# Rescheduling of the attention phase: opening load order, FFN weight streaming moved to the scalar queue, the third transpose chunk moved earlier, and high-part rounding on Pool

A Trainium2 kernel in raw Bass, reviewed for correctness before it was run.

## The reference

~~~python
import numpy as np
import jax
import jax.numpy as jnp
def _softmax(x, axis=-1):
    return jax.nn.softmax(x, axis=axis)
def _gelu(x):
    return jax.nn.gelu(x, approximate=True)
def _silu(x):
    return jax.nn.silu(x)
def _sigmoid(x):
    return jax.nn.sigmoid(x)
def _layernorm(x, axis=-1, eps=1e-05):
    m = jnp.mean(x, axis=axis, keepdims=True)
    v = jnp.var(x, axis=axis, keepdims=True)
    return (x - m) / jnp.sqrt(v + eps)
def _scatter_add(tgt, idx, src, axis=0):
    return tgt.at[idx].add(src)
def _segment_sum(src, seg, n):
    return jax.ops.segment_sum(src, seg, n)
kernel_name = 'mk_seq_postln_d1_jaxref_r4_b1f5cf'
def setup_inputs(seed: int=0):
    np.random.seed(seed)
    _w = jnp.asarray
    def _L0_attn_setup():
        import jax, jax.numpy as jnp
        import numpy as np
        B, SQ, HIDDEN = (2, 512, 512)
        HEADS, GROUPS, KVC = (16, 4, 128)
        HPG = HEADS // GROUPS
        LAYER_INDEX = 1
        SCALE = KVC ** (-0.5)
        key = jax.random.key(seed)
        k1, k2, k3, k4 = jax.random.split(key, 4)
        return {'x': jax.random.normal(k1, (B, SQ, HIDDEN), jnp.float32), 'w_q': jax.random.normal(k2, (HIDDEN, HEADS * KVC), jnp.float32) * 0.02, 'w_kv': jax.random.normal(k3, (HIDDEN, 2 * GROUPS * KVC), jnp.float32) * 0.02, 'w_dense': jax.random.normal(k4, (HEADS * KVC, HIDDEN), jnp.float32) * 0.02}
    _L0_attn_in = _L0_attn_setup()
    def _L0_ffn_setup():
        import jax, jax.numpy as jnp
        import numpy as np
        D_MODEL = 512
        D_EXPERT = 2048
        EPS = 1e-08
        def ternary_quant(w):
            scale = jnp.mean(jnp.abs(w)) + EPS
            q = jnp.clip(jnp.round(w / scale), -1.0, 1.0) * scale
            return w + jax.lax.stop_gradient(q - w)
        key = jax.random.key(seed)
        k_x, k_up, k_gate, k_down = jax.random.split(key, 4)
        std_in = 1.0 / np.sqrt(D_MODEL)
        std_exp = 1.0 / np.sqrt(D_EXPERT)
        return {'x': jax.random.normal(k_x, (4, 512, D_MODEL), dtype=jnp.float32), 'W_up': jax.random.normal(k_up, (D_EXPERT, D_MODEL), dtype=jnp.float32) * std_in, 'W_gate': jax.random.normal(k_gate, (D_EXPERT, D_MODEL), dtype=jnp.float32) * std_in, 'W_down': jax.random.normal(k_down, (D_MODEL, D_EXPERT), dtype=jnp.float32) * std_exp}
    _L0_ffn_in = _L0_ffn_setup()
    _d = {'L0_attn_x': _L0_attn_in['x'], 'L0_attn_w_q': _L0_attn_in['w_q'], 'L0_attn_w_kv': _L0_attn_in['w_kv'], 'L0_attn_w_dense': _L0_attn_in['w_dense'], 'L0_ffn_W_up': _L0_ffn_in['W_up'], 'L0_ffn_W_gate': _L0_ffn_in['W_gate'], 'L0_ffn_W_down': _L0_ffn_in['W_down']}
    _x0 = _d['L0_attn_x']
    _d['L0_attn_x'] = jax.random.normal(jax.random.fold_in(jax.random.key(seed), 1), (4, 512, 512), dtype=_x0.dtype)
    del _x0
    return _d
def reference(L0_attn_x, L0_attn_w_q, L0_attn_w_kv, L0_attn_w_dense, L0_ffn_W_up, L0_ffn_W_gate, L0_ffn_W_down):
    def _L0_attn_ref(x, w_q, w_kv, w_dense):
        import jax, jax.numpy as jnp
        import numpy as np
        B, SQ, HIDDEN = (2, 512, 512)
        HEADS, GROUPS, KVC = (16, 4, 128)
        HPG = HEADS // GROUPS
        LAYER_INDEX = 1
        SCALE = KVC ** (-0.5)
        b, sq, _ = x.shape
        sk = sq
        q = jnp.einsum('bsh,he->bse', x, w_q).reshape(b, sq, GROUPS, HPG, KVC)
        kv = jnp.einsum('bsh,he->bse', x, w_kv)
        k, v = jnp.split(kv, 2, axis=-1)
        k = k.reshape(b, sk, GROUPS, KVC)
        v = v.reshape(b, sk, GROUPS, KVC)
        scores = jnp.einsum('bqgpd,bkgd->bgqpk', q, k) * (SCALE / LAYER_INDEX)
        scores = scores.astype(jnp.float32) * LAYER_INDEX
        causal = jnp.arange(sq)[:, None] >= jnp.arange(sk)[None, :]
        scores = jnp.where(causal[None, None, :, None, :], scores, -jnp.inf)
        probs = jax.nn.softmax(scores, axis=-1).astype(x.dtype)
        ctx = jnp.einsum('bgqpk,bkgd->bqgpd', probs, v).reshape(b, sq, HEADS * KVC)
        return jnp.einsum('bse,eh->bsh', ctx, w_dense)
    def _L0_ffn_ref(x, W_up, W_gate, W_down):
        import jax, jax.numpy as jnp
        import numpy as np
        D_MODEL = 512
        D_EXPERT = 2048
        EPS = 1e-08
        def ternary_quant(w):
            scale = jnp.mean(jnp.abs(w)) + EPS
            q = jnp.clip(jnp.round(w / scale), -1.0, 1.0) * scale
            return w + jax.lax.stop_gradient(q - w)
        wu = ternary_quant(W_up)
        wg = ternary_quant(W_gate)
        wd = ternary_quant(W_down)
        up = jnp.einsum('bsd,ed->bse', x, wu)
        gate = jnp.einsum('bsd,ed->bse', x, wg)
        hidden = jax.nn.silu(up) * gate
        return jnp.einsum('bse,de->bsd', hidden, wd)
    x = L0_attn_x
    x = _layernorm(x + _L0_attn_ref(x, L0_attn_w_q, L0_attn_w_kv, L0_attn_w_dense), axis=-1)
    x = _layernorm(x + _L0_ffn_ref(x, L0_ffn_W_up, L0_ffn_W_gate, L0_ffn_W_down), axis=-1)
    return x
_drawn_inputs = setup_inputs
def setup_inputs(seed=0):
    import zlib
    import numpy as np
    out = dict(_drawn_inputs(seed))
    spreads = {}
    factors = {'L0_attn_w_q': 6.013}
    for name, (base, spread) in spreads.items():
        noise = np.random.default_rng([zlib.crc32(name.encode()), seed]).standard_normal(out[name].shape)
        drawn = base * np.exp(spread * noise) if base else spread * noise
        out[name] = jnp.asarray(drawn.astype(out[name].dtype))
    for name, factor in factors.items():
        out[name] = (out[name] * factor).astype(out[name].dtype)
    return out
~~~

## The kernel before

This version passed the check below.

Parts that the change does not touch are left out, as marked.

~~~python
from contextlib import ExitStack
import concourse.bass as bass
from concourse import mybir
F32 = mybir.dt.float32
F32R = mybir.dt.float32r
ALU = mybir.AluOpType
ACT = mybir.ActivationFunctionType
P = 128
B = 4
S = 512
D = 512
KT = D // P
G = 4
HPG = 4
DH = 128
E = 2048
C = 4
ET = E // C // P
QT = S // P
N = B * HPG
SCALE = DH ** -0.5
LN_EPS = 1e-5
QUANT_EPS = 1e-8
NEG = -3.0e38
TILE_ORDER = (0, 2, 1, 3)
S_PSUM = {0: 0, 2: 128, 1: 512, 3: 1024}
S_SBUF = {0: 0, 2: 128, 1: 512, 3: 768}
PW = 1280
PT_AT = {0: 0, 1: 512, 3: 896, 2: 1024}
PT_CHUNKS = (((0,), 0, 512), ((1, 3), 512, 512), ((2,), 1024, 256))
RAW = 5
FRAW = 4
def layer(nc, x, x_t, w_q, w_k, w_v, w_dense, w_up, w_gate, w_down, out):
    with ExitStack() as ctx:
        def sb(name, shape, dt=F32):
            return ctx.enter_context(nc.sbuf_tensor(name, shape, dt))
        def sem(name):
            return ctx.enter_context(nc.semaphore(name))
# ... lines 39 to 81 left out
        ps = ctx.enter_context(nc.psum_tensor("ps", [P, 8, 512], F32))
        flat = ps[:, :, :].rearrange("p a b -> p (a b)")
        PT_BANKS, Q_BANK, CTX_BANK, OUT_BANK = (3, 4, 3), 5, 6, 7
        UP_BANK, GATE_BANK, DOWN_BANK, LN_BANK = 0, 2, 6, 4
# ... lines 86 to 148 left out
        up_ready = sem("up_ready")
        gate_ready = sem("gate_ready")
        down_ready = sem("down_ready")
        silu_done = sem("silu_done")
        hid_done = sem("hid_done")
        hid_hi = sem("hid_hi")
        hid_split = sem("hid_split")
        down_added = sem("down_added")
        stored = sem("stored")
        first = ([("x", 0, 0), ("k", 0, 0), ("x", 0, 1), ("q", 0, 0), ("x", 0, 2), ("x", 0, 3), ("v", 0, 0)]
                 + [("q", 0, h) for h in (1, 2, 3)] + [("x", b, k) for b in (1, 2, 3) for k in range(KT)])
        current = [("d", 0, h) for h in range(HPG)]
        ahead = [("k", 1, 0), ("q", 1, 0), ("v", 1, 0), ("q", 1, 1), ("q", 1, 2), ("q", 1, 3)]
        PER_G = len(current) + len(ahead)
        assert PER_G % RAW == 0
        N_FIRST = len(first)
        slot_of = {}
        landed_at = {}
        for m, piece in enumerate(first):
            slot_of["first", piece] = m % RAW
            landed_at["first", piece] = 16 * (m // RAW + 1)
        for m, piece in enumerate(current + ahead):
            slot_of["loop", piece] = (N_FIRST + m) % RAW
            landed_at["loop", piece] = 16 * ((N_FIRST + m) // RAW + 1)
        PER_SLOT = 16 * (PER_G // RAW)
        on_vector = ([("x", 0, k) for k in range(KT)] + [("k", 0, 0), ("q", 0, 0), ("v", 0, 0), ("q", 0, 1)])
        on_vector.sort(key=first.index)
        on_pool_x = [p for p in first if p[0] == "x" and p not in on_vector]
        on_pool_w = [p for p in first if p[0] != "x" and p not in on_vector]
        NW_FIRST = len(on_pool_w)
        def parts(piece):
            kind, i, j = piece
            at = slice(i * S, (i + 1) * S)
            return {"x": lambda: (xt_hi[:, j, at], xt_lo[:, j, at]),
                    "k": lambda: (wk_hi[:], wk_lo[:]), "v": lambda: (wv_hi[:], wv_lo[:]),
                    "q": lambda: (wa_hi[:, j, :], wa_lo[:, j, :]),
                    "d": lambda: (wd_hi[:, j, :], wd_lo[:, j, :])}[kind]()
        def source(piece, g):
            kind, ahead_by, j = piece
            if kind == "x":
                return x_t[ahead_by, j]
            at = g if ahead_by == 0 else nc.s_assert_within(g + 1, 1, G - 1, skip_runtime_bounds_check_because="the branch holds it below the last")
            return {"k": w_k, "v": w_v}[kind][at] if kind in "kv" else {"q": w_q, "d": w_dense}[kind][at, j]
        START = 5
        block = ctx.enter_context(nc.Block())
        @block.sync
        def _(sp):
            def release(piece):
                if piece in on_vector:
                    sp.wait_ge(first_split, on_vector.index(piece) + 1)
                elif piece in on_pool_x:
                    sp.wait_ge(x_split_pool, on_pool_x.index(piece) + 1)
                else:
                    sp.wait_ge(w_split, on_pool_w.index(piece) + 1)
            for m, piece in enumerate(first):
                if m >= RAW:
                    release(first[m - RAW])
                sp.dma_start(raw[:, m % RAW, :], source(piece, 0)).then_inc(raw_landed[m % RAW], 16)
                if m == 12:
                    for b in range(B):
                        sp.dma_start(resid[:, b * QT:(b + 1) * QT, :], x_nat[b]).then_inc(resid_loaded, 16)
            for piece in first[-RAW:]:
                release(piece)
            with sp.Fori(0, G) as g:
                def load(m):
                    piece = (current + ahead)[m]
                    s = slot_of["loop", piece]
                    if m >= RAW:
                        sp.wait_ge(w_split, g * PER_G + NW_FIRST + m - RAW + 1)
                    sp.dma_start(raw[:, s, :], source(piece, g)).then_inc(raw_landed[s], 16)
                def load_ffn(n):
                    which, et = divmod(n, ET)
                    s = n % FRAW
                    if n >= FRAW:
                        sp.wait_ge(abs_done, START + g * 3 * ET + n - FRAW + 1)
                    sp.dma_start(fraw[:, s, :], (w_up, w_gate, w_down)[which][g, et]).then_inc(fraw_landed[s], 16)
                sp.wait_ge(w_split, g * PER_G + NW_FIRST)
                sp.wait_ge(abs_done, START + g * 3 * ET)
                for m in range(4):
                    load(m)
                for n in range(3 * ET):
                    load_ffn(n)
                    with_next = {5: (4,), 6: (5,), 7: (6,), 8: (7,), 9: (8,)}
                    if n in with_next:
                        with sp.If(g < G - 1):
                            for m in with_next[n]:
                                load(m)
                with sp.If(g < G - 1):
                    load(9)
            sp.wait_ge(abs_done, START + G * 3 * ET)
            order0 = [(w, et) for et in range(ET) for w in (0, 1)]
            for m, (w, et) in enumerate(order0):
                if m >= FRAW:
                    sp.wait_ge(tern_done, m - FRAW + 1)
                sp.dma_start(fraw[:, m % FRAW, :], (w_up, w_gate)[w][0, et]).then_inc(fraw_landed[m % FRAW], 16)
            with sp.Fori(0, C) as c:
                for m in range(3 * ET):
                    if m < ET:
                        sp.wait_ge(tern_done, c * 3 * ET + 2 * ET + m - FRAW + 1)
                        sp.dma_start(fraw[:, m % FRAW, :], w_down[c, m]).then_inc(fraw_landed[m % FRAW], 16)
                with sp.If(c < C - 1):
                    for m, (w, et) in enumerate(order0):
                        m += ET
                        sp.wait_ge(tern_done, c * 3 * ET + 2 * ET + m - FRAW + 1)
                        sp.dma_start(fraw[:, m % FRAW, :], (w_up, w_gate)[w][nc.s_assert_within(c + 1, 1, C - 1, skip_runtime_bounds_check_because="the branch holds it below the last"), et]).then_inc(
                            fraw_landed[m % FRAW], 16)
            for b in range(B):
                sp.wait_ge(ln_done, B * QT + (b + 1) * QT)
                sp.dma_start(out_nat[b], resid[:, b * QT:(b + 1) * QT, :]).then_inc(stored, 16)
            sp.wait_ge(stored, 16 * B)
        @block.gpsimd
        def _(pool):
            nc.gpsimd.memset(mask[:], 0.0).then_inc(zeroed, 1)
            nc.gpsimd.memset(ident[:], 0.0).then_inc(zeroed, 1)
            nc.gpsimd.memset(ones[:], 1.0).then_inc(consts, 1)
            nc.gpsimd.memset(power[:], -0.5).then_inc(consts, 1)
            nc.gpsimd.memset(abs_tot[:], 0.0).then_inc(consts, 1)
            pool.wait_ge(zeroed, 2)
            nc.gpsimd.affine_select(out=mask[:, S - P:S], in_=mask[:, S - P:S], compare_op=ALU.is_ge, fill=NEG,
                                    base=0, pattern=[[-1, P]], channel_multiplier=1).then_inc(consts, 1)
            nc.gpsimd.affine_select(out=ident[:], in_=ident[:], compare_op=ALU.not_equal, fill=1.0,
                                    base=0, pattern=[[-1, P]], channel_multiplier=1).then_inc(consts, 1)
            def wait_apart():
                pool.sem_inc(pool_passed, 1)
            pool.sem_inc(wk_split, 1)
            pool.sem_inc(wv_split, 1)
            pool.sem_inc(wq_split, 2)
            def weight(piece, phase, base_landed, n_hi):
                s = slot_of[phase, piece]
                pool.wait_ge(raw_landed[s], base_landed + landed_at[phase, piece])
                hi, lo = parts(piece)
                done = {"k": wk_split, "v": wv_split, "q": wq_split, "d": wd_split}[piece[0]]
                wait_apart()
                nc.gpsimd.tensor_copy(hi, raw[:, s, :]).then_inc(w_hi_done, 1)
                pool.wait_ge(w_hi_done, n_hi)
                nc.gpsimd.tensor_tensor(lo, raw[:, s, :], hi.bitcast(F32), ALU.subtract).then_inc(w_split, 1)
                pool.wait_ge(w_split, n_hi)
                pool.sem_inc(done, 1)
            for m, piece in enumerate(on_pool_w):
                weight(piece, "first", 0, m + 1)
            for m, piece in enumerate(on_pool_x):
                s = slot_of["first", piece]
                pool.wait_ge(raw_landed[s], landed_at["first", piece])
                hi, lo = parts(piece)
                nc.gpsimd.tensor_copy(hi, raw[:, s, :]).then_inc(x_hi_pool, 1)
                pool.wait_ge(x_hi_pool, m + 1)
                nc.gpsimd.tensor_tensor(lo, raw[:, s, :], hi.bitcast(F32), ALU.subtract).then_inc(x_split_pool, 1)
            with pool.Fori(0, G) as g:
                for n in range(N):
                    if n in (2, 3):
                        pool.wait_ge(out_ready, START + g * N)
                        for m in (2 * (n - 2), 2 * (n - 2) + 1):
                            weight(current[m], "loop", g * PER_SLOT, g * PER_G + NW_FIRST + m + 1)
                    when = {12: (0, 1), 13: (2, 3), 14: (4,), 15: (5,)}
                    if n in when:
                        with pool.If(g < G - 1):
                            for m in when[n]:
                                kind, _, j = ahead[m]
                                if kind == "k":
                                    pool.wait_ge(k_ready, g * B + B)
                                elif kind == "v":
                                    pool.wait_ge(vt_ready, g * B + B)
# ... lines 311 to 313 left out
            def one_over_std(batches):
                pool.wait_ge(stats_done, batches + 1)
                nc.gpsimd.tensor_scalar(std[:], mv[:, :, 1], LN_EPS, None, ALU.add).then_inc(std_done, 1)
                pool.wait_ge(std_done, batches + 1)
                nc.gpsimd.tensor_tensor(rstd[:], std[:], power[:], ALU.pow).then_inc(rstd_done, 1)
            for batches in range(2 * B):
                one_over_std(batches)
        @block.scalar
        def _(act):
# ... lines 323 to 325 left out
            for m, piece in enumerate(on_vector):
                s = slot_of["first", piece]
                act.wait_ge(raw_landed[s], landed_at["first", piece])
                copy(parts(piece)[0], raw[:, s, :]).then_inc(first_hi, 1)
            act.wait_ge(k_ready, 1)
            copy(kt_hi[:], ps[:, OUT_BANK, :]).then_inc(k_hi, 1)
            act.wait_ge(q_ready, 1)
            copy(qt_hi[:], ps[:, Q_BANK, :]).then_inc(q_hi, 1)
            def pt_evacuate(head, chunk):
                _, at, w = PT_CHUNKS[chunk]
                act.wait_ge(pt_ready, START + head * 3 - 2 + chunk)
                copy(pt_hi[:, at:at + w], ps[:, PT_BANKS[chunk], 0:w]).then_inc(pt_hi_done, 1)
            def ctx_evacuate(head, b, h):
                act.wait_ge(ctx_ready, START + head)
                copy(mid_hi[:, b % 2, h, :], ps[:, CTX_BANK, :]).then_inc(ctx_hi, 1)
            def next_q(g, n):
                act.wait_ge(q_ready, g * N + n + 2)
                copy(qt_hi[:], ps[:, Q_BANK, :]).then_inc(q_hi, 1)
            def next_k(g, b):
                act.wait_ge(k_ready, g * B + b + 2)
                copy(kt_hi[:], ps[:, OUT_BANK, :]).then_inc(k_hi, 1)
            with act.Fori(0, G) as g:
                for n in range(N):
                    b, h = divmod(n, HPG)
                    before = (b, h - 1) if h else ((b - 1) % B, HPG - 1)
                    if n:
                        pt_evacuate(g * N + n, 0)
                        pt_evacuate(g * N + n, 1)
                    else:
                        with act.If(g > 0):
                            pt_evacuate(g * N + n, 0)
                            pt_evacuate(g * N + n, 1)
                    act.wait_ge(negmax_done, g * N + n + 1)
                    for i in TILE_ORDER:
                        t = probs[:, n % 2, S_SBUF[i]:S_SBUF[i] + P * (i + 1)]
                        nc.scalar.activation(t, t, ACT.Exp, bias=negmax[:, n % 2, i:i + 1], scale=SCALE,
                                             accum_out=rowsum[:, n % 2, i:i + 1]).then_inc(exp_done, 1)
                    if n < N - 1:
                        next_q(g, n)
                    else:
                        with act.If(g < G - 1):
                            next_q(g, n)
                    if n:
                        pt_evacuate(g * N + n, 2)
                    else:
                        with act.If(g > 0):
                            pt_evacuate(g * N + n, 2)
                    if h == 3:
                        if b < B - 1:
                            next_k(g, b)
                        else:
                            with act.If(g < G - 1):
                                next_k(g, b)
                    if h == 0:
                        act.wait_ge(vt_ready, g * B + b + 1)
                        copy(vt[:], ps[:, OUT_BANK, :]).then_inc(vt_copied, 1)
                    if n:
                        ctx_evacuate(g * N + n, *before)
                    else:
                        with act.If(g > 0):
                            ctx_evacuate(g * N + n, *before)
                    if h == 0:
                        act.wait_ge(v_ready, g * B + b + 1)
                        copy(v_hi[:], ps[:, OUT_BANK, :]).then_inc(v_hi_done, 1)
                    if n < 3 * ET:
                        which, et = divmod(n, ET)
                        s = n % FRAW
                        act.wait_ge(fraw_landed[s], g * 16 * (3 * ET // FRAW) + 16 * (n // FRAW + 1))
                        act.wait_ge(abs_added, START + g)
                        nc.scalar.activation(fraw[:, s, :], fraw[:, s, :], ACT.Abs,
                                             accum_out=abs_part[:, which, et:et + 1]).then_inc(abs_done, 1)
            for chunk in range(3):
                pt_evacuate(G * N, chunk)
            ctx_evacuate(G * N, B - 1, HPG - 1)
            def x1_transposed(b):
                for k in range(KT):
                    act.wait_ge(x1t_ready, b * KT + k + 1)
                    copy(xt_hi[:, k, b * S:(b + 1) * S], ps[:, LN_BANK + k % 2, :]).then_inc(x1t_hi, 1)
            x1_transposed(0)
            with act.Fori(0, C) as c:
                for u in range(N):
                    b, et = divmod(u, ET)
                    act.wait_ge(up_ready, c * N + u + 1)
                    if u >= 2:
                        act.wait_ge(hid_done, START + c * N + u - 1)
                    nc.scalar.activation(sil[:, u % 2, :], ps[:, UP_BANK + u % 2, :], ACT.Silu,
                                         scale=scales[:, 0:1]).then_inc(silu_done, 1)
                    act.wait_ge(hid_done, START + c * N + u + 1)
                    copy(mid_hi[:, b % 2, et, :], hid[:, u % 2, :]).then_inc(hid_hi, 1)
                    if et == 1 and b < B - 1:
                        with act.If(c < 1):
                            x1_transposed(b + 1)
        @block.vector
        def _(dve):
# ... lines 420 to 422 left out
            def link(ins):
                links[0] += 1
                ins.then_inc(step, 1)
                dve.wait_ge(step, links[0])
            def low(lo, src, hi):
                return nc.vector.tensor_tensor(lo, src, hi.bitcast(F32), ALU.subtract)
            for m, piece in enumerate(on_vector):
                hi, lo = parts(piece)
                dve.wait_ge(first_hi, m + 1)
                low(lo, raw[:, slot_of["first", piece], :], hi).then_inc(first_split, 1)
            dve.wait_ge(k_hi, 1)
            low(kt_lo[:], ps[:, OUT_BANK, :], kt_hi[:]).then_inc(k_split, 1)
            dve.wait_ge(q_hi, 1)
            low(qt_lo[:], ps[:, Q_BANK, :], qt_hi[:]).then_inc(q_split, 1)
            dve.wait_ge(consts, 5)
            def pt_low(head, chunk):
                _, at, w = PT_CHUNKS[chunk]
                dve.wait_ge(pt_hi_done, START + head * 3 - 2 + chunk)
                low(pt_lo[:, at:at + w], ps[:, PT_BANKS[chunk], 0:w], pt_hi[:, at:at + w]).then_inc(pt_split, 1)
            def ctx_low(head, b, h):
                dve.wait_ge(ctx_hi, START + head)
# ... lines 444 to 447 left out
            def next_k(g, b):
                dve.wait_ge(k_hi, g * B + b + 2)
                low(kt_lo[:], ps[:, OUT_BANK, :], kt_hi[:]).then_inc(k_split, 1)
            def add_out(tiles, b, t):
                dve.wait_ge(out_ready, START + tiles)
                dve.wait_ge(resid_loaded, 16 * B)
                r = resid[:, b * QT + t, :]
                nc.vector.tensor_tensor(r, ps[:, OUT_BANK, :], r, ALU.add).then_inc(out_added, 1)
            with dve.Fori(0, G) as g:
                for n in range(N):
# ... lines 458 to 462 left out
                    else:
                        with dve.If(g > 0):
                            pt_low(g * N + n, 0)
                            pt_low(g * N + n, 1)
                    for a, i in enumerate(TILE_ORDER):
                        w = P * (i + 1)
                        if a != 1:
                            dve.wait_ge(scores_ready, (g * N + n) * 3 + max(a, 1))
                            dve.sem_inc(dve_passed, 1)
                        nc.vector.tensor_tensor_reduce(
                            out=probs[:, n % 2, S_SBUF[i]:S_SBUF[i] + w], in0=flat[:, S_PSUM[i]:S_PSUM[i] + w],
                            in1=mask[:, S - w:S], scale=1.0, scalar=NEG, op0=ALU.add, op1=ALU.max,
                            accum_out=rowmax[:, n % 2, i:i + 1]).then_inc(masked, 1)
                    dve.wait_ge(masked, START + (g * N + n) * 4 + 4)
                    nc.vector.tensor_scalar(negmax[:, n % 2, :], rowmax[:, n % 2, :], -SCALE, None,
                                            ALU.mult).then_inc(negmax_done, 1)
                    tiles = {1: (0, 1), 2: (2, 3)}.get(h)
                    if tiles:
                        if b:
                            add_out(g * N + (b - 1) * QT + tiles[0] + 1, b - 1, tiles[0])
                        else:
                            with dve.If(g > 0):
                                add_out(g * N - QT + tiles[0] + 1, B - 1, tiles[0])
                    if n < N - 1:
                        next_q(g, n)
                    else:
                        with dve.If(g < G - 1):
                            next_q(g, n)
                    if n:
                        pt_low(g * N + n, 2)
                    else:
                        with dve.If(g > 0):
                            pt_low(g * N + n, 2)
                    dve.wait_ge(exp_done, (g * N + n) * 4 + 4)
                    nc.vector.reciprocal(rinv[:, n % 2, :], rowsum[:, n % 2, :]).then_inc(rinv_done, 1)
                    dve.wait_ge(rinv_done, g * N + n + 1)
                    for i in TILE_ORDER:
                        t = probs[:, n % 2, S_SBUF[i]:S_SBUF[i] + P * (i + 1)]
                        nc.vector.tensor_scalar(t, t, rinv[:, n % 2, i:i + 1], None, ALU.mult).then_inc(normed, 1)
                    if tiles:
                        if b:
                            add_out(g * N + (b - 1) * QT + tiles[1] + 1, b - 1, tiles[1])
                        else:
                            with dve.If(g > 0):
                                add_out(g * N - QT + tiles[1] + 1, B - 1, tiles[1])
                    if h == 3:
# ... lines 509 to 518 left out
                    if h == 0:
                        dve.wait_ge(v_hi_done, g * B + b + 1)
                        low(v_lo[:], ps[:, OUT_BANK, :], v_hi[:]).then_inc(v_split, 1)
                dve.wait_ge(abs_done, START + (g + 1) * 3 * ET)
                dve.wait_ge(abs_added, START + g)
                nc.vector.tensor_tensor(abs_tot[:], abs_tot[:], abs_part[:], ALU.add).then_inc(abs_added, 1)
# ... lines 525 to 535 left out
            def take_stats(b, t):
                nc.vector.bn_stats(stats[:, t, :], resid[:, b * QT + t, :]).then_inc(bn_done, 1)
            def layer_norm(b, batches):
                dve.wait_ge(bn_done, (batches + 1) * QT)
# ... lines 540 to 544 left out
                for t in range(QT):
                    r = resid[:, b * QT + t, :]
                    nc.vector.tensor_scalar(r, r, mv[:, t, 0:1], rstd[:, t:t + 1], ALU.subtract,
                                            ALU.mult).then_inc(ln_done, 1)
            def x1_transposed(b):
                for k in range(KT):
                    dve.wait_ge(x1t_hi, b * KT + k + 1)
                    low(xt_lo[:, k, b * S:(b + 1) * S], ps[:, LN_BANK + k % 2, :],
                        xt_hi[:, k, b * S:(b + 1) * S]).then_inc(x1t_split, 1)
            def ternary(which, et, base, m, pieces):
                src = fraw[:, m % FRAW, :]
                dst = (wa_hi, wa_lo, wd_hi)[which][:, et, :]
                dve.wait_ge(fraw_landed[m % FRAW], base + LANDED0 + 16 * (m // FRAW + 1))
                if m:
                    dve.wait_ge(tern_done, pieces)
                nc.vector.tensor_scalar(vt[:], src, nthr[:, which:which + 1], None, ALU.is_lt).then_inc(below_done, 1)
                dve.wait_ge(below_done, pieces + 1)
                nc.vector.scalar_tensor_tensor(dst, src, thr[:, which:which + 1], vt[:], ALU.is_gt,
# ... lines 563 to 576 left out
            def add_down(tiles, b, t):
                dve.wait_ge(down_ready, START + tiles)
                r = resid[:, b * QT + t, :]
                nc.vector.scalar_tensor_tensor(r, ps[:, DOWN_BANK + t % 2, :], scales[:, 3:4], r,
                                               ALU.mult, ALU.add).then_inc(down_added, 1)
            with dve.Fori(0, C) as c:
                PER_C = 16 * (3 * ET // FRAW)
                for u in range(N):
# ... lines 585 to 589 left out
                    nc.vector.tensor_tensor(hid[:, u % 2, :], ps[:, GATE_BANK + u % 2, :], sil[:, u % 2, :],
                                            ALU.mult).then_inc(hid_done, 1)
                    for t in {1: (0, 1), 2: (2, 3)}.get(et, ()):
                        if b:
# ... lines 594 to 597 left out
                    dve.wait_ge(hid_hi, c * N + u + 1)
                    low(mid_lo[:, b % 2, et, :], hid[:, u % 2, :], mid_hi[:, b % 2, et, :]).then_inc(hid_split, 1)
                    if et == 0 and b < B - 1:
                        with dve.If(c < 1):
# ... lines 602 to 631 left out
        def _(pe):
# ... lines 633 to 646 left out
            def x_of(b):
                pe.wait_ge(x_split_pool, b * KT)
            def q_project(b, h):
                project(Q_BANK, wa_hi[:, h, :], wa_lo[:, h, :], b).then_inc(q_ready, 1)
            def k_project(b):
                project(OUT_BANK, wk_hi[:], wk_lo[:], b).then_inc(k_ready, 1)
            def transpose_chunk(par, chunk):
                js, _, _ = PT_CHUNKS[chunk]
                at = 0
                for j in js:
                    for i in range(j, QT):
                        last = nc.tensor.transpose(ps[:, PT_BANKS[chunk], at:at + P],
                                                   probs[:, par, S_SBUF[i] + j * P:S_SBUF[i] + (j + 1) * P], ident[:])
                        at += P
                last.then_inc(pt_ready, 1)
            def transposes_ab(heads, par):
                pe.wait_ge(normed, START + heads * 4 + 4)
# ... lines 664 to 669 left out
            def pv(heads, batches):
# ... lines 671 to 674 left out
                for j in (0, 1, 3, 2):
                    w = S - j * P
                    at = PT_AT[j]
                    for v, p in ((v_hi, pt_hi), (v_hi, pt_lo), (v_lo, pt_hi)):
                        last = mm(ps[:, CTX_BANK, j * P:S], v[:, j * P:(j + 1) * P], p[:, at:at + w],
                                  start=n == 0, stop=n == 3 * QT - 1)
                        n += 1
                last.then_inc(ctx_ready, 1)
            def out_tile(tiles, par, t):
                pe.wait_ge(out_added, START + tiles)
                at = slice(t * P, (t + 1) * P)
                product(ps[:, OUT_BANK, :], [
                    t for h in range(HPG) for t in (
                        (mid_hi[:, par, h, at], wd_hi[:, h, :]),
                        (mid_hi[:, par, h, at], wd_lo[:, h, :]),
                        (mid_lo[:, par, h, at], wd_hi[:, h, :]))]).then_inc(out_ready, 1)
            need = {p: n + 1 for n, p in enumerate(on_vector)}
            pe.wait_ge(first_split, max(need["x", 0, KT - 1], need["k", 0, 0]))
            k_project(0)
            pe.wait_ge(first_split, need["q", 0, 0])
            q_project(0, 0)
            pe.wait_ge(first_split, len(on_vector))
            pe.wait_ge(consts, 5)
            with pe.Fori(0, G) as g:
                for n in range(N):
                    b, h = divmod(n, HPG)
                    if n:
                        transposes_ab(g * N + n - 1, (n - 1) % 2)
                    else:
                        with pe.If(g > 0):
                            transposes_ab(g * N + n - 1, (n - 1) % 2)
                    pe.wait_ge(q_split, g * N + n + 1)
                    if h == 0:
                        pe.wait_ge(k_split, g * B + b + 1)
                    pe.wait_ge(masked, START + (g * N + n) * 4)
                    for i in TILE_ORDER:
                        at, w = slice(i * P, (i + 1) * P), P * (i + 1)
                        last = product(flat[:, S_PSUM[i]:S_PSUM[i] + w], [
                            (qt_hi[:, at], kt_hi[:, 0:w]), (qt_hi[:, at], kt_lo[:, 0:w]), (qt_lo[:, at], kt_hi[:, 0:w])])
                        if i:
                            last.then_inc(scores_ready, 1)
                    tiles = {1: (0, 1), 2: (2, 3)}.get(h)
                    def out_of_batch_before(t, first):
                        if b:
                            if first:
                                pe.wait_ge(ctx_split, START + g * N + b * HPG)
                                pe.wait_ge(v_split, START + g * B + b + 1)
                                if b == 1:
                                    pe.wait_ge(wd_split, (g + 1) * HPG)
                            out_tile(g * N + (b - 1) * QT + t, (b - 1) % 2, t)
                        else:
                            with pe.If(g > 0):
                                if first:
                                    pe.wait_ge(ctx_split, START + g * N)
                                    pe.wait_ge(v_split, START + g * B + b + 1)
# ... lines 730 to 732 left out
                    def next_q():
                        nb, nh = divmod((n + 1) % N, HPG)
                        if nh == 0:
                            x_of(nb)
                        if nb == 0:
                            pe.wait_ge(wq_split, (g + (1 if n == N - 1 else 0)) * HPG + nh + 1)
                        q_project(nb, nh)
                    if n < N - 1:
                        next_q()
                    else:
                        with pe.If(g < G - 1):
                            next_q()
                    if n:
                        transposes_c(g * N + n - 1, (n - 1) % 2)
                    else:
                        with pe.If(g > 0):
                            transposes_c(g * N + n - 1, (n - 1) % 2)
                    if tiles:
                        out_of_batch_before(tiles[1], False)
                    if h == 3:
                        if b < B - 1:
                            pe.wait_ge(out_added, START + g * N + b * QT)
                            k_project(b + 1)
                        else:
                            with pe.If(g < G - 1):
                                pe.wait_ge(out_added, START + g * N + b * QT)
                                pe.wait_ge(wk_split, g + 2)
                                k_project(0)
                    if h == 0:
                        if b == 0:
                            pe.wait_ge(wv_split, g + 1)
                        project(OUT_BANK, wv_hi[:], wv_lo[:], b).then_inc(vt_ready, 1)
                    def pv_before():
                        pv(g * N + n - 1, g * B + (b if h else b - 1) + 1)
# ... lines 767 to 771 left out
                    if h == 0:
                        pe.wait_ge(vt_copied, g * B + b + 1)
                        for t in range(QT):
                            last = nc.tensor.transpose(ps[:, OUT_BANK, t * P:(t + 1) * P], vt[:, t * P:(t + 1) * P], ident[:])
                        last.then_inc(v_ready, 1)
            transposes_ab(G * N - 1, (N - 1) % 2)
            pe.wait_ge(tot_done, 1)
            mm(ps[:, UP_BANK, 0:3], ones[:], abs_sum[:, 0:3], start=True, stop=True).then_inc(tot_ready, 1)
            transposes_c(G * N - 1, (N - 1) % 2)
            pv(G * N - 1, G * B)
            pe.wait_ge(ctx_split, START + G * N)
            def x1_transposed(b):
                pe.wait_ge(ln_done, (b + 1) * QT)
                for k in range(KT):
                    if b * KT + k >= 2:
                        pe.wait_ge(x1t_split, b * KT + k - 1)
                    for t in range(QT):
                        last = nc.tensor.transpose(ps[:, LN_BANK + k % 2, t * P:(t + 1) * P],
                                                   resid[:, b * QT + t, k * P:(k + 1) * P], ident[:])
                    last.then_inc(x1t_ready, 1)
            for t in range(QT):
                out_tile(G * N - QT + t, (B - 1) % 2, t)
# ... lines 794 to 808 left out
            with pe.Fori(0, C) as c:
                for u in range(N):
                    b, et = divmod(u, ET)
                    if et == 0:
                        pe.wait_ge(x1t_split, (b + 1) * KT)
                    if u >= 2:
                        pe.wait_ge(hid_done, START + c * N + u - 1)
                    else:
                        pe.wait_ge(hid_done, START + c * N)
                    if b == 0:
                        pe.wait_ge(tern_done, c * 3 * ET + 2 * et + 2)
                    half(UP_BANK + u % 2, wa_hi[:, et, :], b).then_inc(up_ready, 1)
                    half(GATE_BANK + u % 2, wa_lo[:, et, :], b).then_inc(gate_ready, 1)
                    for t in {1: (0, 1), 2: (2, 3)}.get(et, ()):
                        if b:
# ... lines 824 to 839 left out
def kernel(**inputs):
# ... lines 841 to 859 left out
    args = [nc.dram_tensor(f"in_{name}", a.shape, mybir.dt.from_np(a.dtype), kind="ExternalInput").ap()
            for name, a in arrays.items()]
    args.append(nc.dram_tensor("out", (B, S, D), F32, kind="ExternalOutput").ap())
# ... lines 863 to 866 left out
~~~

## The change

The change shortens the start and the attention loop. The first K projection begins as each slice of x arrives, and the residual loads move behind all the opening pieces. The scalar engine streams the FFN weights for the absolute sums itself, three pieces ahead, so SP only feeds the attention weights. The third chunk of transposed probabilities is produced and split before the exponentials, and Pool forms its float32r high parts with a multiply by a broadcast tile of ones.

~~~diff
--- before.py
+++ after.py
@@ -154,9 +154,9 @@
         hid_hi = sem("hid_hi")
         hid_split = sem("hid_split")
         down_added = sem("down_added")
         stored = sem("stored")
-        first = ([("x", 0, 0), ("k", 0, 0), ("x", 0, 1), ("q", 0, 0), ("x", 0, 2), ("x", 0, 3), ("v", 0, 0)]
+        first = ([("k", 0, 0)] + [("x", 0, k) for k in range(KT)] + [("q", 0, 0), ("v", 0, 0)]
                  + [("q", 0, h) for h in (1, 2, 3)] + [("x", b, k) for b in (1, 2, 3) for k in range(KT)])
         current = [("d", 0, h) for h in range(HPG)]
         ahead = [("k", 1, 0), ("q", 1, 0), ("v", 1, 0), ("q", 1, 1), ("q", 1, 2), ("q", 1, 3)]
         PER_G = len(current) + len(ahead)
@@ -182,13 +182,16 @@
             return {"x": lambda: (xt_hi[:, j, at], xt_lo[:, j, at]),
                     "k": lambda: (wk_hi[:], wk_lo[:]), "v": lambda: (wv_hi[:], wv_lo[:]),
                     "q": lambda: (wa_hi[:, j, :], wa_lo[:, j, :]),
                     "d": lambda: (wd_hi[:, j, :], wd_lo[:, j, :])}[kind]()
+        def after(i, n):
+            return nc.s_assert_within(i + 1, 1, n - 1,
+                                      skip_runtime_bounds_check_because="under If(i < n - 1)")
         def source(piece, g):
             kind, ahead_by, j = piece
             if kind == "x":
                 return x_t[ahead_by, j]
-            at = g if ahead_by == 0 else nc.s_assert_within(g + 1, 1, G - 1, skip_runtime_bounds_check_because="the branch holds it below the last")
+            at = after(g, G) if ahead_by else g
             return {"k": w_k, "v": w_v}[kind][at] if kind in "kv" else {"q": w_q, "d": w_dense}[kind][at, j]
         START = 5
         block = ctx.enter_context(nc.Block())
         @block.sync
@@ -203,11 +206,10 @@
             for m, piece in enumerate(first):
                 if m >= RAW:
                     release(first[m - RAW])
                 sp.dma_start(raw[:, m % RAW, :], source(piece, 0)).then_inc(raw_landed[m % RAW], 16)
-                if m == 12:
-                    for b in range(B):
-                        sp.dma_start(resid[:, b * QT:(b + 1) * QT, :], x_nat[b]).then_inc(resid_loaded, 16)
+            for b in range(B):
+                sp.dma_start(resid[:, b * QT:(b + 1) * QT, :], x_nat[b]).then_inc(resid_loaded, 16)
             for piece in first[-RAW:]:
                 release(piece)
             with sp.Fori(0, G) as g:
                 def load(m):
@@ -215,27 +217,14 @@
                     s = slot_of["loop", piece]
                     if m >= RAW:
                         sp.wait_ge(w_split, g * PER_G + NW_FIRST + m - RAW + 1)
                     sp.dma_start(raw[:, s, :], source(piece, g)).then_inc(raw_landed[s], 16)
-                def load_ffn(n):
-                    which, et = divmod(n, ET)
-                    s = n % FRAW
-                    if n >= FRAW:
-                        sp.wait_ge(abs_done, START + g * 3 * ET + n - FRAW + 1)
-                    sp.dma_start(fraw[:, s, :], (w_up, w_gate, w_down)[which][g, et]).then_inc(fraw_landed[s], 16)
                 sp.wait_ge(w_split, g * PER_G + NW_FIRST)
-                sp.wait_ge(abs_done, START + g * 3 * ET)
-                for m in range(4):
+                for m in range(len(current)):
                     load(m)
-                for n in range(3 * ET):
-                    load_ffn(n)
-                    with_next = {5: (4,), 6: (5,), 7: (6,), 8: (7,), 9: (8,)}
-                    if n in with_next:
-                        with sp.If(g < G - 1):
-                            for m in with_next[n]:
-                                load(m)
                 with sp.If(g < G - 1):
-                    load(9)
+                    for m in range(len(current), PER_G):
+                        load(m)
             sp.wait_ge(abs_done, START + G * 3 * ET)
             order0 = [(w, et) for et in range(ET) for w in (0, 1)]
             for m, (w, et) in enumerate(order0):
                 if m >= FRAW:
@@ -249,9 +238,9 @@
                 with sp.If(c < C - 1):
                     for m, (w, et) in enumerate(order0):
                         m += ET
                         sp.wait_ge(tern_done, c * 3 * ET + 2 * ET + m - FRAW + 1)
-                        sp.dma_start(fraw[:, m % FRAW, :], (w_up, w_gate)[w][nc.s_assert_within(c + 1, 1, C - 1, skip_runtime_bounds_check_because="the branch holds it below the last"), et]).then_inc(
+                        sp.dma_start(fraw[:, m % FRAW, :], (w_up, w_gate)[w][after(c, C), et]).then_inc(
                             fraw_landed[m % FRAW], 16)
             for b in range(B):
                 sp.wait_ge(ln_done, B * QT + (b + 1) * QT)
                 sp.dma_start(out_nat[b], resid[:, b * QT:(b + 1) * QT, :]).then_inc(stored, 16)
@@ -269,8 +258,12 @@
             nc.gpsimd.affine_select(out=ident[:], in_=ident[:], compare_op=ALU.not_equal, fill=1.0,
                                     base=0, pattern=[[-1, P]], channel_multiplier=1).then_inc(consts, 1)
             def wait_apart():
                 pool.sem_inc(pool_passed, 1)
+            def round_to(dst, src):
+                wide = ones[:, 0:P].unsqueeze(1).to_broadcast([P, 4, P])
+                return nc.gpsimd.tensor_tensor(dst.rearrange("p (a b) -> p a b", b=P),
+                                               src.rearrange("p (a b) -> p a b", b=P), wide, ALU.mult)
             pool.sem_inc(wk_split, 1)
             pool.sem_inc(wv_split, 1)
             pool.sem_inc(wq_split, 2)
             def weight(piece, phase, base_landed, n_hi):
@@ -278,9 +271,9 @@
                 pool.wait_ge(raw_landed[s], base_landed + landed_at[phase, piece])
                 hi, lo = parts(piece)
                 done = {"k": wk_split, "v": wv_split, "q": wq_split, "d": wd_split}[piece[0]]
                 wait_apart()
-                nc.gpsimd.tensor_copy(hi, raw[:, s, :]).then_inc(w_hi_done, 1)
+                round_to(hi, raw[:, s, :]).then_inc(w_hi_done, 1)
                 pool.wait_ge(w_hi_done, n_hi)
                 nc.gpsimd.tensor_tensor(lo, raw[:, s, :], hi.bitcast(F32), ALU.subtract).then_inc(w_split, 1)
                 pool.wait_ge(w_split, n_hi)
                 pool.sem_inc(done, 1)
@@ -289,9 +282,9 @@
             for m, piece in enumerate(on_pool_x):
                 s = slot_of["first", piece]
                 pool.wait_ge(raw_landed[s], landed_at["first", piece])
                 hi, lo = parts(piece)
-                nc.gpsimd.tensor_copy(hi, raw[:, s, :]).then_inc(x_hi_pool, 1)
+                round_to(hi, raw[:, s, :]).then_inc(x_hi_pool, 1)
                 pool.wait_ge(x_hi_pool, m + 1)
                 nc.gpsimd.tensor_tensor(lo, raw[:, s, :], hi.bitcast(F32), ALU.subtract).then_inc(x_split_pool, 1)
             with pool.Fori(0, G) as g:
                 for n in range(N):
@@ -343,8 +336,14 @@
                 copy(qt_hi[:], ps[:, Q_BANK, :]).then_inc(q_hi, 1)
             def next_k(g, b):
                 act.wait_ge(k_ready, g * B + b + 2)
                 copy(kt_hi[:], ps[:, OUT_BANK, :]).then_inc(k_hi, 1)
+            def load_ffn(at, n):
+                which, et = divmod(n, ET)
+                act.dma_start(fraw[:, n % FRAW, :], (w_up, w_gate, w_down)[which][at, et]).then_inc(
+                    fraw_landed[n % FRAW], 16)
+            for n in range(FRAW - 1):
+                load_ffn(0, n)
             with act.Fori(0, G) as g:
                 for n in range(N):
                     b, h = divmod(n, HPG)
                     before = (b, h - 1) if h else ((b - 1) % B, HPG - 1)
@@ -354,8 +353,13 @@
                     else:
                         with act.If(g > 0):
                             pt_evacuate(g * N + n, 0)
                             pt_evacuate(g * N + n, 1)
+                    if n:
+                        pt_evacuate(g * N + n, 2)
+                    else:
+                        with act.If(g > 0):
+                            pt_evacuate(g * N + n, 2)
                     act.wait_ge(negmax_done, g * N + n + 1)
                     for i in TILE_ORDER:
                         t = probs[:, n % 2, S_SBUF[i]:S_SBUF[i] + P * (i + 1)]
                         nc.scalar.activation(t, t, ACT.Exp, bias=negmax[:, n % 2, i:i + 1], scale=SCALE,
@@ -364,13 +368,8 @@
                         next_q(g, n)
                     else:
                         with act.If(g < G - 1):
                             next_q(g, n)
-                    if n:
-                        pt_evacuate(g * N + n, 2)
-                    else:
-                        with act.If(g > 0):
-                            pt_evacuate(g * N + n, 2)
                     if h == 3:
                         if b < B - 1:
                             next_k(g, b)
                         else:
@@ -393,8 +392,15 @@
                         act.wait_ge(fraw_landed[s], g * 16 * (3 * ET // FRAW) + 16 * (n // FRAW + 1))
                         act.wait_ge(abs_added, START + g)
                         nc.scalar.activation(fraw[:, s, :], fraw[:, s, :], ACT.Abs,
                                              accum_out=abs_part[:, which, et:et + 1]).then_inc(abs_done, 1)
+                        if n + FRAW - 1 < 3 * ET:
+                            act.wait_ge(abs_done, START + g * 3 * ET + n)
+                            load_ffn(g, n + FRAW - 1)
+                        else:
+                            with act.If(g < G - 1):
+                                act.wait_ge(abs_done, START + g * 3 * ET + n)
+                                load_ffn(after(g, G), n + FRAW - 1 - 3 * ET)
             for chunk in range(3):
                 pt_evacuate(G * N, chunk)
             ctx_evacuate(G * N, B - 1, HPG - 1)
             def x1_transposed(b):
@@ -475,8 +481,13 @@
                             accum_out=rowmax[:, n % 2, i:i + 1]).then_inc(masked, 1)
                     dve.wait_ge(masked, START + (g * N + n) * 4 + 4)
                     nc.vector.tensor_scalar(negmax[:, n % 2, :], rowmax[:, n % 2, :], -SCALE, None,
                                             ALU.mult).then_inc(negmax_done, 1)
+                    if n:
+                        pt_low(g * N + n, 2)
+                    else:
+                        with dve.If(g > 0):
+                            pt_low(g * N + n, 2)
                     tiles = {1: (0, 1), 2: (2, 3)}.get(h)
                     if tiles:
                         if b:
                             add_out(g * N + (b - 1) * QT + tiles[0] + 1, b - 1, tiles[0])
@@ -487,13 +498,8 @@
                         next_q(g, n)
                     else:
                         with dve.If(g < G - 1):
                             next_q(g, n)
-                    if n:
-                        pt_low(g * N + n, 2)
-                    else:
-                        with dve.If(g > 0):
-                            pt_low(g * N + n, 2)
                     dve.wait_ge(exp_done, (g * N + n) * 4 + 4)
                     nc.vector.reciprocal(rinv[:, n % 2, :], rowsum[:, n % 2, :]).then_inc(rinv_done, 1)
                     dve.wait_ge(rinv_done, g * N + n + 1)
                     for i in TILE_ORDER:
@@ -688,10 +694,15 @@
                         (mid_hi[:, par, h, at], wd_hi[:, h, :]),
                         (mid_hi[:, par, h, at], wd_lo[:, h, :]),
                         (mid_lo[:, par, h, at], wd_hi[:, h, :]))]).then_inc(out_ready, 1)
             need = {p: n + 1 for n, p in enumerate(on_vector)}
-            pe.wait_ge(first_split, max(need["x", 0, KT - 1], need["k", 0, 0]))
-            k_project(0)
+            for k in range(KT):
+                pe.wait_ge(first_split, need["x", 0, k])
+                at = slice(k * P, (k + 1) * P)
+                for n, (w, v) in enumerate(((wk_hi, xt_hi), (wk_hi, xt_lo), (wk_lo, xt_hi))):
+                    last = mm(ps[:, OUT_BANK, :], w[:, at], v[:, k, 0:S], start=k + n == 0,
+                              stop=k == KT - 1 and n == 2)
+            last.then_inc(k_ready, 1)
             pe.wait_ge(first_split, need["q", 0, 0])
             q_project(0, 0)
             pe.wait_ge(first_split, len(on_vector))
             pe.wait_ge(consts, 5)
@@ -712,8 +723,13 @@
                         last = product(flat[:, S_PSUM[i]:S_PSUM[i] + w], [
                             (qt_hi[:, at], kt_hi[:, 0:w]), (qt_hi[:, at], kt_lo[:, 0:w]), (qt_lo[:, at], kt_hi[:, 0:w])])
                         if i:
                             last.then_inc(scores_ready, 1)
+                    if n:
+                        transposes_c(g * N + n - 1, (n - 1) % 2)
+                    else:
+                        with pe.If(g > 0):
+                            transposes_c(g * N + n - 1, (n - 1) % 2)
                     tiles = {1: (0, 1), 2: (2, 3)}.get(h)
                     def out_of_batch_before(t, first):
                         if b:
                             if first:
@@ -741,13 +757,8 @@
                         next_q()
                     else:
                         with pe.If(g < G - 1):
                             next_q()
-                    if n:
-                        transposes_c(g * N + n - 1, (n - 1) % 2)
-                    else:
-                        with pe.If(g > 0):
-                            transposes_c(g * N + n - 1, (n - 1) % 2)
                     if tiles:
                         out_of_batch_before(tiles[1], False)
                     if h == 3:
                         if b < B - 1:
~~~

## The check

The check is the build for the chip, then a run in the instruction-level simulator with its race detector on. The run must end, and the outputs must be finite and agree with the reference within bounds. The ways it can end:

A. it passes
B. a data race: two accesses to the same memory (SBUF, PSUM or DRAM) that nothing orders, a PSUM bank conflict among them
C. a semaphore race: a wait that different increments can meet, or an increment or clear that is not ordered with a wait and can change what the wait sees
D. deadlock or hang: instructions wait on each other for ever, whether the build finds the cycle, the simulator stops, or the run times out
E. NaN or inf turns up in an output or on the way
F. wrong values: finite, but they differ from the reference by more than the check allows
G. a read of memory that was never written or still holds another tile's data, or an access out of bounds
H. the build refuses the kernel: no space, an operand or instruction that the hardware rules do not allow, or a check of the builder such as low-precision accumulation
I. the chip stops the program with an error

## The review, before the run

**FFN streaming on the scalar queue.** The prologue loads pieces 0 to 2. Trip `n` then loads piece `n + 3` into slot `(n - 1) % 4`.
- Before the load, `act.wait_ge(abs_done, START + g * 3 * ET + n)` requires the Abs on piece n-1, the slot's last holder. At n=0 with g>0 it covers piece 11 (slot 3). At n=9, 10 and 11 the next group's pieces 0, 1 and 2 replace pieces 8, 9 and 10.
- Loads total 3 + 48 - 3 = 48, which is 12 per slot, or 192 counts. The Abs wait `g * 48 + 16 * (n // 4 + 1)` matches, with one DMA in flight per slot.
- SP reuses `fraw` and `fraw_landed` only after `abs_done` reaches `START + G * 3 * ET`, so the two issuers are ordered. Safe.

**SP loop.** Loads 5 to 9 wait for `w_split` of piece m-5, the previous holder of the slot. Load 4 is covered by the wait at the head of the trip for g>0, and at g=0 by the `release` calls before the loop. Load 9 needs piece 4, which Pool splits at n=12 without needing load 9. No cycle.

**Opening order.** The new `first` still has 22 pieces and two Pool weights, so `N_FIRST` and `NW_FIRST` hold. `on_vector` becomes k, x0 to x3, q0, v0, q1. Each `need["x", 0, k]` (2 to 5) also covers k. The open-coded K projection starts the group once and stops it once in `OUT_BANK`. `resid_loaded` still reaches 64 before `add_out`, and nothing the residual loads wait on needs them.

**Chunk 2 moved.** PE runs it after the scores, ACT before Exp, DVE after `negmax`.
- Bank 3 is shared by chunks 0 and 2. DVE's `pt_low(…, 0)` is still ahead of the scores it masks, so PE's `pt_split` dependency on chunk 0 can be met.
- ACT's chunk 2 needs only PE's `pt_ready`, and DVE's needs only ACT. No loop of waits.
- `pt_hi[:, 1024:1280]` is rewritten after `pt_ready`, which PE raises after the earlier `pv`. The part of `transposes_c` that is left out is unchanged.

**`round_to` on Pool.** This deserves the least trust. The shapes agree: three [P, 4, P] views, with a step of 0 over `ones`. Multiplying by 1.0 and writing float32r rounds as the copy did, and `lo` is still the exact remainder.

Its ordering is different, because Pool now reads `ones`. The only producer is `nc.gpsimd.memset(ones[:], 1.0).then_inc(consts, 1)`. Pool's only wait on its own setup is `pool.wait_ge(zeroed, 2)`, which covers the `mask` and `ident` memsets issued before it. Pool never waits on `consts`.

The first `round_to` is for ("q", 0, 2), m=8. It waits for `raw_landed[3]`. SP issued that DMA after `first_split` reached 4, and that chain is DMA, ACT copy, DVE subtract. DVE's `dve.wait_ge(consts, 5)` comes after that loop, and PE's comes later too. `pool.sem_inc(pool_passed, 1)` is not a wait. So no semaphore path runs from the end of the memset to this read.

The older Pool read of `power` was covered, since `stats_done` comes from DVE after its wait on `consts`.

The rest of the kernel guards same-engine hazards by semaphore: `zeroed`, `w_hi_done`, `x_hi_pool` and `std_done` on Pool, and `dve.wait_ge(tern_done, pieces)` for the reuse of `vt`. That suggests a detector that does not accept program order on one engine.

The counter-argument is the Trainium skill's "GPSIMD Engine Reference": each core serves its own 16 partitions and begins the next instruction after its share of the last. The hazard it names is a read of partitions that another core wrote. This read is lane to lane, so a detector modelling cores would accept it. In time the memset is also long finished, so wrong values are unlikely. The missing `pool.wait_ge(consts, …)` would show as an ordering report.

**Other.** The `after` helper gives the same bounds as before, under the same branches.

Chances: A 0.33, B 0.57, C 0.02, D 0.02, E 0.01, F 0.01, G 0.01, H 0.03, I 0.00.

Forecast: B

## The result

The version failed with a data race.

~~~text
RaceCondition: Single-core race (core 0)
READ(ones) without proper synchronization with prior op WRITE(ones) which is Pool instruction #7, but this READ is only synchronized with Pool instructions through #6.
Prior Instruction I-302 :  PL Memset out=[dt.float32@ones_set:[[128, 128], [1, 128]]] mode=Const constant=1065353216  update:S[consts]++1
Current Instruction I-317 :  PL TensorTensor out=[dt.float32r@wa_hi_set+1024:[[2048, 128], [1, 512]]] in=[dt.float32@raw_set+1536:[[2560, 128], [1, 512]], dt.float32@ones_set:[[128, 128], [0, 4], [1, 128]]] op=AluOpType.mult  update:S[w_hi_done]++1
~~~

## The repair

A later version passed the same check. Against the failing version:

~~~diff
--- before.py
+++ after.py
@@ -257,18 +257,19 @@
                                     base=0, pattern=[[-1, P]], channel_multiplier=1).then_inc(consts, 1)
             nc.gpsimd.affine_select(out=ident[:], in_=ident[:], compare_op=ALU.not_equal, fill=1.0,
                                     base=0, pattern=[[-1, P]], channel_multiplier=1).then_inc(consts, 1)
             def wait_apart():
                 pool.sem_inc(pool_passed, 1)
             def round_to(dst, src):
                 wide = ones[:, 0:P].unsqueeze(1).to_broadcast([P, 4, P])
                 return nc.gpsimd.tensor_tensor(dst.rearrange("p (a b) -> p a b", b=P),
                                                src.rearrange("p (a b) -> p a b", b=P), wide, ALU.mult)
+            pool.wait_ge(consts, 5)
             pool.sem_inc(wk_split, 1)
             pool.sem_inc(wv_split, 1)
             pool.sem_inc(wq_split, 2)
             def weight(piece, phase, base_landed, n_hi):
                 s = slot_of[phase, piece]
                 pool.wait_ge(raw_landed[s], base_landed + landed_at[phase, piece])
                 hi, lo = parts(piece)
                 done = {"k": wk_split, "v": wv_split, "q": wq_split, "d": wd_split}[piece[0]]
                 wait_apart()
~~~

## Why

The change replaces `nc.gpsimd.tensor_copy(hi, raw[:, s, :])` with `round_to(hi, raw[:, s, :])`. The new helper multiplies by `wide = ones[:, 0:P].unsqueeze(1).to_broadcast([P, 4, P])`. A Pool instruction that read only `raw` now also reads `ones`, so it needs an ordering after whatever wrote `ones`.

The writer is `nc.gpsimd.memset(ones[:], 1.0).then_inc(consts, 1)`, the third memset on Pool. The wait that follows is `pool.wait_ge(zeroed, 2)`. Only the memsets of `mask` and `ident` raise `zeroed`, and both stand before the memset of `ones`.

The message says the write is Pool instruction #7 and the read is synchronized only through #6. That fits `ident` being #6 and `ones` being #7, the next in code order. What the numbers below these stand for is not printed.

The reader in the message can be identified by its addresses. The output `wa_hi_set+1024` is `wa_hi[:, 2, :]`, since each row is 512 elements. The input `raw_set+1536` is slot 3 of 5. In the new `first`, the piece at index 8 is `("q", 0, 2)`, and 8 % 5 is 3. So this is the first call of `weight`, with m=8 in `first`.

Before that read, Pool waits on `raw_landed[3]`. SP issued that DMA after `release(first[3])`, where `first[3]` is `("x", 0, 2)`, which means `first_split` at 4. The chain behind `first_split` is a DMA, an ACT copy and a DVE subtract, and in the lines printed none of these waits on `consts`. `dve.wait_ge(consts, 5)` comes after that DVE loop, and `pe.wait_ge(consts, 5)` comes after PE's opening projections. The `sem_inc` calls in between are not waits. No semaphore edge reaches the read from the end of the memset, and the detector does not accept Pool's program order in its place.

The version before the change had the same setup and passed. Its consumers of `consts` on DVE and PE waited for all five increments, and its copies on Pool did not read `ones`.

The repair is one line, `pool.wait_ge(consts, 5)`, placed after the setup and before the first `weight` call. `consts` is raised by the memsets of `ones`, `power` and `abs_tot` and by the two `affine_select` instructions, which makes five. A wait for 5 can only be met when all of them are complete, so the memset of `ones` is certainly done. The wait cannot lock Pool, because all five increments come from Pool instructions ahead of it and those need only `zeroed`.

This is a cure and not a silencing. It makes the reader wait on the producer's completion, and the ordering covers every later `round_to` too. The later version passed with that line alone. The other lines in the repair's hunk are context. The opening order, the FFN streaming on ACT and the moved chunk needed no change to pass.

The evidence leaves two things open. The output holds one report, so it does not show whether any later `round_to` would have been reported as well. By the message's "through" wording, the wait on `w_hi_done` may have covered them. A smaller wait value on `consts` was not run.

## On a chip

Harm on a chip is unlikely but not excluded. The Trainium skill's page "GPSIMD Engine Reference" says that consecutive Pool instructions are no barrier between cores and names reads of partitions that another core wrote; by that page each core serves its own 16 partitions, so by the code each core here reads only partitions it filled itself, several instructions and a DMA wait earlier. No chip run is shown.

## The review in hindsight

The forecast was right, and the review named the cause. The deciding step was to ask which wait on Pool covers the new operand. It found that `zeroed` stops at `ident` and that "Pool never waits on `consts`". It then followed `raw_landed[3]` back through `first_split` and found no path to the memset.

The instruction it named, the split of `("q", 0, 2)` at m=8, is the one whose addresses appear in the message. It judged how strict the detector is from the kernel's own same-engine waits, such as `zeroed`, `w_hi_done` and `std_done`. The result bears that reading out.

The parts it closed as safe were the FFN streaming, the SP loop, the opening order and the moved chunk. All of them passed unchanged in the repaired version. No real flaw shows.

## What to carry to other kernels

When an instruction is swapped for one that reads an extra operand, find the writer of that operand and the wait that covers it, even if both are on the same engine. A wait placed after a producer in the code is no proof: check which increments feed its semaphore, since here `zeroed` stopped one memset short. A constant that other engines guard with their own wait is not thereby guarded on the engine that made it. Where nothing else raises a setup semaphore, a wait for its full count leaves no doubt about which increments met it; check that the producer in question is one of them.
